# A change to a kernel

A Trainium2 kernel in raw Bass. Each change is traced through the code before it is run; then its result is given, and at the end why.

## The inputs

The reference program's inputs, by name, type and shape:

~~~text
x: float32 [6250, 256]
src: int32 [100000]
dst: int32 [100000]
L0_gnn_Wsrc: float32 [256, 256]
L0_gnn_bsrc: float32 [256]
L0_gnn_Wdst: float32 [256, 256]
L0_gnn_bdst: float32 [256]
L0_gnn_Wval: float32 [256, 256]
L0_gnn_bval: float32 [256]
L0_gnn_attn: float32 [1, 8, 32]
L0_mix_kln_weight: float32 [8, 1, 32]
L0_mix_kln_bias: float32 [8, 1, 32]
L0_mix_vln_weight: float32 [8, 1, 32]
L0_mix_vln_bias: float32 [8, 1, 32]
L0_ffn_Wr: float32 [256, 8]
L0_ffn_br: float32 [8]
L0_ffn_W1: float32 [8, 256, 512]
L0_ffn_b1: float32 [8, 512]
L0_ffn_W2: float32 [8, 512, 256]
L0_ffn_b2: float32 [8, 256]
L0_ffn_gamma: float32 [256]
L0_ffn_beta: float32 [256]
~~~

## The kernel

This version passes the check below. Parts that the changes do not touch are left out, as marked.

~~~python
import concourse.bass as bass
from concourse import mybir
from concourse.alu_op_type import AluOpType as ALU
from contextlib import ExitStack
FP32 = mybir.dt.float32
I32 = mybir.dt.int32
U32 = mybir.dt.uint32
I16 = mybir.dt.int16
ACT = mybir.ActivationFunctionType
AX = mybir.AxisListType
N_NODES, N_EDGES, D, HEADS, EXPERTS, FF = 6250, 100000, 256, 8, 8, 512
P = 128
HC = D // HEADS
NT = -(-N_NODES // P)
NP = NT * P
G = 7
NG = NT // G
CHUNKS = P // HEADS
BLOCKS = -(-N_EDGES // (CHUNKS * P))
ET = CHUNKS * BLOCKS
EP = ET * P
CE = BLOCKS * P
U = 16
H = 4
# ... lines 25 to 27 left out
MSG = D + HEADS
PAD_NODE = NP - 1
FAR = 1e37
LN_EPS, MIX_EPS = 1e-5, 1e-5
# ... lines 32 to 35 left out
C_IDENT, C_BLOCK, C_IOTA = 0, P, 2 * P
# ... lines 37 to 40 left out
C_END = C_ONE + 1
# ... lines 42 to 45 left out
class Steps:
    def __init__(self, eng, sem):
        self.eng, self.sem, self.base, self.k, self.i, self.n = eng, sem, 0, 0, None, 0
    def done(self, ins):
        ins.then_inc(self.sem, 1)
        self.k += 1
    def value(self):
        return self.base + self.k if self.i is None else self.i * self.n + (self.base + self.k)
    def link(self, ins):
        self.done(ins)
        self.eng.wait_ge(self.sem, self.value())
    def enter(self, i, n, first):
        self.base, self.k, self.i, self.n = self.base + self.k - first * n, 0, i, n
    def leave(self, last):
        assert self.k == self.n, (self.k, self.n)
        self.base, self.k, self.i = self.base + last * self.n, 0, None
def gps_layer(nc, a, out, dram):
    ctx = ExitStack()
    with ctx:
        def sb(stack, name, shape, dt=FP32):
            return stack.enter_context(nc.sbuf_tensor(name, shape, dt))
        def sem(name):
            return ctx.enter_context(nc.semaphore(name))
        r1 = sb(ctx, "r1", [P, NT * D + 2])
        r2 = sb(ctx, "r2", [P, NT * MSG])
        r3 = sb(ctx, "r3", [P, NT * D])
        const = sb(ctx, "const", [P, C_END])
        rows = sb(ctx, "rows", [P, 3 * D])
        bank01 = ctx.enter_context(nc.psum_tensor("bank01", [P, 2, 512], FP32))
        bank = [bank01[:, 0, :], bank01[:, 1, :]] + [
            ctx.enter_context(nc.psum_tensor(f"bank{i}", [P, 512], FP32)) for i in range(2, 8)]
        ident = const[:, C_IDENT:C_IDENT + P]
        tiles = lambda r: r[:, 0:NT * D].rearrange("p (t d) -> p t d", d=D)
        X, XT_ALL, FDST = tiles(r1), tiles(r2), tiles(r3)
        unsorted = sb(ctx, "unsorted", [1, 1], I32)
        node_phase(nc, ctx, sb, sem, a, dram, X, XT_ALL, FDST, r2, unsorted, const, rows, bank, ident)
        sort_phase(nc, ctx, sb, sem, a, dram, r1, r2, unsorted, const)
        scores = r1[:, 0:ET * HEADS]
        weights = r1[:, ET * HEADS:2 * ET * HEADS]
# ... lines 85 to 92 stand in the diff
        stats = sb(loc, "stats", [P, G, 6])
        aggr = sb(loc, "aggr", [P, G, 2])
        mv = sb(loc, "mv", [P, NT, 2])
        rs = sb(loc, "rs", [P, 4, NT])
        xn = sb(loc, "xn", [P, G, D])
# ... lines 98 to 101 left out
        small = sb(loc, "small", [P, 3, G * HEADS])
# ... lines 103 to 108 left out
        x_loaded, stats_done = sem("x_loaded"), sem("stats_done")
        x_in, w_in, ones_set = sem("x_in"), sem("w_in"), sem("ones_set")
        dve_a, dve_b = sem("dve_a"), sem("dve_b")
        rstd_sq = sem("rstd_sq")
        var_ready = sem("var_ready")
# ... lines 114 to 121 left out
        h_rows = dram["h"].rearrange("(t p) d -> p t d", p=P)
        base_rows = dram["base"].rearrange("(t p) d -> p t d", p=P)
        srow, scol = sem("srow"), sem("scol")
        mu = lambda t: mv[:, bass.ds(t, 1), 0:1].rearrange("p a b -> p (a b)")
        col = lambda k, t: rs[:, k, bass.ds(t, 1)]
# ... lines 127 to 130 left out
        with nc.Block() as block:
            @block.sync
            def _(sp):
                sp.dma_start(line[:, :], a["dst_line"]).then_inc(line_in, 16)
                sp.dma_start(wcat[:, :, :], a["wcat"]).then_inc(w_in, 16)
                sp.dma_start(const[:, :], a["const"]).then_inc(w_in, 16)
                sp.dma_start(rows[:, :], a["proj_bias"].partition_broadcast(P)).then_inc(w_in, 16)
                with sp.Fori(0, NG) as g:
                    sp.dma_start(X[:, bass.ds(g * G, G), :], x_rows[:, bass.ds(g * G, G), :]).then_inc(x_in, 16)
                    sp.wait_ge(x_in, g * 16 + 16)
                    sp.sem_inc(x_loaded, 1)
                for name in TABLES:
                    sp.dma_start(dram["t_" + name], a[name]).then_inc(tables_out, 16)
                sp.wait_ge(tables_out, 16 * len(TABLES))
            @block.gpsimd
            def _(pool):
                pool.memset(z[:, :, :, P:P + 1], 1.0).then_inc(ones_set, 1)
            @block.vector
            def _(dve):
# ... lines 150 to 154 left out
                with dve.Fori(0, NG) as g:
# ... lines 156 to 160 left out
                    dve.sem_inc(stats_done, 1)
# ... lines 162 to 167 left out
                dve.tensor_scalar(rs[:, 0, :], var, LN_EPS, None, ALU.add).then_inc(var_ready, 1)
# ... lines 169 to 172 left out
                dve.tensor_scalar(rs[:, 3, :], rs[:, 3, :], LN_EPS, None, ALU.add).then_inc(var_ready, 1)
# ... lines 174 to 178 left out
            def _(pe):
                pe.wait_ge(fall, 2)
                pe.wait_ge(w_in, 48)
                pe.matmul(bank[0][0:1, 0:1], most, const[0:LINES, C_ONE:C_ONE + 1], start=True, stop=True
                          ).then_inc(fall_sum, 1)
            @block.scalar
            def _(act):
                act.wait_ge(var_ready, 1)
                act.activation(rs[:, 2, :], rs[:, 0, :], ACT.Sqrt).then_inc(rstd_sq, 1)
                act.wait_ge(var_ready, 2)
                act.activation(rs[:, 2, :], rs[:, 3, :], ACT.Sqrt).then_inc(rstd_sq, 1)
# ... lines 190 to 192 left out
        with nc.Block() as block:
            @block.vector
            def _(dve):
                st = Steps(dve, dve_b)
                def evac(g, us):
                    for u in us:
# ... lines 199 to 203 left out
                        dve.scalar_tensor_tensor(pj[:, s, :], b[0][:, :], col(1, g * G + u), rows[:, 0:2 * D],
                                                 ALU.mult, ALU.add).then_inc(pj_ready, 1)
                        dve.scalar_tensor_tensor(FDST[:, bass.ds(g * G + u, 1), :].rearrange("p a d -> p (a d)"),
                                                 b[1][:, 0:D], col(1, g * G + u), rows[:, 2 * D:3 * D],
                                                 ALU.mult, ALU.add).then_inc(proj_done, 1)
                def group(g, before):
                    first = isinstance(g, int) and g == 0
# ... lines 211 to 213 left out
                    for u in range(G):
                        t = g * G + u
                        dve.tensor_scalar(xn[:, u, :], X[:, bass.ds(t, 1), :].rearrange("p a d -> p (a d)"),
                                          mu(t), col(0, t), ALU.subtract, ALU.mult).then_inc(xn_ready, 1)
# ... lines 218 to 223 left out
                    dve.scalar_tensor_tensor(heads(dz), bc(small[:, 0, :]), -1.0 / HC, heads(xn),
                                             ALU.mult, ALU.add).then_inc(dz_ready, 1)
                    before(range(4, 6))
                    dve.wait_ge(sq_ready, g + 1)
                    dve.tensor_reduce(small[:, 1, :], heads(sq), AX.X, ALU.add).then_inc(ss_ready, 1)
# ... lines 229 to 250 left out
            def _(act):
                def group(g):
                    first = isinstance(g, int) and g == 0
# ... lines 254 to 273 left out
            def _(pool):
                with pool.Fori(0, NG) as g:
                    pool.wait_ge(xt_ready, g * 4 + 4)
                    pool.tensor_copy(XT_ALL[:, bass.ds(g * G, G), :], xt[:, :, :]).then_inc(xt_kept, 1)
            @block.tensor
            def _(pe):
# ... lines 280 to 286 left out
                def group(g, before):
                    first = isinstance(g, int) and g == 0
# ... lines 289 to 339 left out
            def _(sp):
                sp.dma_start(kvw[:, :], a["mix_rows"].partition_broadcast(P)).then_inc(kvin, 16)
                sp.dma_start(kvc[:, :], a["mix_cols"]).then_inc(kvin, 16)
                with sp.Fori(0, NG) as g:
                    sp.wait_ge(base_ready, g * G + G)
                    sp.dma_start(base_rows[:, bass.ds(g * G, G), :], hst[:, :, :]).then_inc(base_stored, 16)
                sp.wait_ge(base_stored, NG * 16)
# ... lines 347 to 368 left out
                def group(g):
                    if not isinstance(g, int):
                        dve.wait_ge(base_stored, g * 16)
                    for u in range(G):
                        dve.wait_ge(mix_in_psum, g * G + (u + 1))
                        dve.tensor_tensor(hst[:, u, :], bank[2 + u % 4][:, 0:D],
                                          X[:, bass.ds(g * G + u, 1), :].rearrange("p a d -> p (a d)"),
                                          ALU.add).then_inc(base_ready, 1)
# ... lines 377 to 380 left out
            def _(act):
                act.activation(xt[:, :, :], XT_ALL[:, 0:G, :], ACT.Copy).then_inc(xt_again, 1)
                with act.Fori(1, NG) as g:
                    act.wait_ge(mix_in_psum, g * G)
                    act.activation(xt[:, :, :], XT_ALL[:, bass.ds(g * G, G), :], ACT.Copy).then_inc(xt_again, 1)
# ... lines 386 to 391 left out
                def group(g):
                    pe.wait_ge(xt_again, g + 1)
                    for u in range(G):
                        if not (isinstance(g, int) and u < 4):
                            pe.wait_ge(base_ready, g * G + reuse(u, 4))
                        for f in range(2):
                            last = pe.matmul(bank[2 + u % 4][:, f * P:(f + 1) * P], xt[:, u, f * P:(f + 1) * P],
                                             kv[:, f, :], start=True, stop=True)
                        last.then_inc(mix_in_psum, 1)
# ... lines 401 to 421 left out
def sort_phase(nc, ctx, sb, sem, a, dram, r1, r2, unsorted, const):
    with ExitStack() as loc:
        dst = sb(loc, "so_dst", [P, ET], I32)
        src = sb(loc, "so_src", [P, ET], I32)
# ... lines 426 to 527 left out
def score_phase(nc, ctx, sb, sem, a, dram, FDST, scores, r2, const, rows, bank, ident):
    with ExitStack() as loc:
        src = sb(loc, "src", [P, ET], I32)
# ... lines 531 to 553 left out
            def _(sp):
                sp.dma_start(src[:, :], dram["t_src_t"]).then_inc(in_s, 16)
                sp.dma_start(dline[:, :], dram["t_dst_line"][:, 1:1 + LW]).then_inc(in_s, 16)
                sp.dma_start(dlast[0:1, :], dram["t_dst_last"]).then_inc(in_s, 16)
                sp.dma_start(attn[:, 0:D], a["attn"].partition_broadcast(P)).then_inc(in_s, 16)
                sp.dma_start(attn[:, D:2 * D], a["attn"].partition_broadcast(P)).then_inc(in_s, 16)
                sp.wait_ge(d16, 1)
                sp.dma_start(d16_line, dline16[:, :]).then_inc(d16_out, 16)
                sp.wait_ge(d16_out, 16)
            @block.vector
            def _(dve):
                dve.wait_ge(in_s, 80)
                dve.tensor_copy(dline16[:, :], dline[:, :]).then_inc(d16, 1)
                dve.tensor_scalar(dlast[0:1, :], dlast[0:1, :], 7, None, ALU.arith_shift_right).then_inc(dl, 1)
        def dtile(eng, s):
            return eng.value_load(dlast[0:1, bass.ds(s, 1)], min_val=0, max_val=NT - 1)
        with nc.Block() as block:
            @block.gpsimd
            def _(pool):
                def rnd(i):
                    first = isinstance(i, int)
# ... lines 575 to 589 left out
            def _(sp):
                def rnd(i):
                    first = isinstance(i, int)
# ... lines 593 to 657 left out
            def _(pe):
# ... lines 659 to 661 left out
                def rnd(i):
                    first = isinstance(i, int)
                    for q in range(Q):
# ... lines 665 to 669 left out
                        def pair(d, start, k):
                            pe.wait_ge(oht_ready, d + (s + 1))
                            for u in us:
                                ins = pe.matmul(dest(u), oht[:, hf, k, (u % H) * P:(u % H + 1) * P],
# ... lines 674 to 703 left out
def softmax_phase(nc, ctx, sb, sem, dram, r2, r3, scores, r1, bank, ident, weights):
    with ExitStack() as loc:
# ... lines 706 to 711 left out
        sc = r3[:, 0:CE]
# ... lines 713 to 721 left out
            def _(sp):
                for h in range(HEADS):
                    sp.dma_start(dst_c[h * CHUNKS:(h + 1) * CHUNKS, :], dram["t_dst_chunks"]).then_inc(in_c, 16)
            @block.scalar
            def _(act):
                def group(g):
                    if not isinstance(g, int):
                        act.wait_ge(tin, g * 2)
                    for u in range(G):
                        act.activation(stage[:, u, :].rearrange("p (h j) -> p h j", h=HEADS),
                                       sc4[:, bass.ds(g * G + u, 1), :, :].rearrange("p a h j -> p (a h) j"),
                                       ACT.Copy).then_inc(staged, 1)
                group(0)
                with act.Fori(1, NG) as g:
                    group(g)
            @block.tensor
            def _(pe):
                def group(g):
                    for k in range(2):
                        if not isinstance(g, int):
                            pe.wait_ge(tout, g * 2 + (k - 1))
                        n = 4 - k
                        pe.wait_ge(staged, g * G + (4 * k + n))
                        for u in range(n):
                            last = pe.transpose(bank[k][:, u * P:(u + 1) * P], stage[:, 4 * k + u, :], ident)
                        last.then_inc(tin, 1)
# ... lines 748 to 796 left out
        with nc.Block() as block:
            @block.vector
            def _(dve):
                def group(g):
                    if not isinstance(g, int):
                        dve.wait_ge(wps, g * 2)
                    sl = bass.ds(g * G * P, G * P)
                    dve.tensor_tensor(stage[:, :, :].rearrange("p u q -> p (u q)"), sc[:, sl], top[:, sl],
                                      ALU.subtract).then_inc(sub, 1)
                    for k in range(2):
                        n = 4 - k
                        dve.wait_ge(wps, g * 2 + (k + 1))
                        for u in range(n):
                            ins = dve.tensor_copy(
                                w4[:, bass.ds(g * G + 4 * k + u, 1), :, :].rearrange("p a h j -> p (a h) j"),
                                bank[k][:, u * P:(u + 1) * P].rearrange("p (h j) -> p h j", h=HEADS))
                        ins.then_inc(wev, 1)
# ... lines 814 to 817 left out
            def _(act):
                def group(g):
                    act.wait_ge(sub, g + 1)
                    if not isinstance(g, int):
                        act.wait_ge(wps, g * 2)
                    act.activation(stage2[:, :, :], stage[:, :, :], ACT.Exp).then_inc(ex, 1)
                group(0)
                with act.Fori(1, NG) as g:
                    group(g)
            @block.tensor
            def _(pe):
                def group(g):
                    pe.wait_ge(ex, g + 1)
                    for k in range(2):
                        if not isinstance(g, int):
                            pe.wait_ge(wev, g * 2 + (k - 1))
                        for u in range(4 - k):
                            last = pe.transpose(bank[k][:, u * P:(u + 1) * P], stage2[:, 4 * k + u, :], ident)
                        last.then_inc(wps, 1)
                group(0)
                with pe.Fori(1, NG) as g:
                    group(g)
def message_phase(nc, ctx, sb, sem, a, dram, weights, r2, r3, const, bank01):
    with ExitStack() as loc:
# ... lines 842 to 848 left out
        acc = r2[:, :].rearrange("p (t m) -> p t m", m=MSG)
# ... lines 850 to 856 left out
        with nc.Block() as block:
            @block.sync
            def _(sp):
                sp.dma_start(dst[:, :], dram["t_dst_t"]).then_inc(in_m, 16)
                sp.dma_start(dlast[0:1, :], dram["t_dst_last"]).then_inc(in_m, 16)
            @block.vector
            def _(dve):
                dve.wait_ge(in_m, 32)
                dve.tensor_copy(dstf[:, :], dst[:, :])
                dve.memset(zero[:, :], 0.0)
                dve.memset(msg[:, :, :], 0.0)
                dve.tensor_scalar(dlast[0:1, :], dlast[0:1, :], 7, None, ALU.arith_shift_right).then_inc(dl2, 1)
        def dtile(eng, s):
            return eng.value_load(dlast[0:1, bass.ds(s, 1)], min_val=0, max_val=NT - 1)
        with nc.Block() as block:
            @block.sync
            def _(sp):
                def rnd(i):
                    for q in range(Q):
                        if not isinstance(i, int):
                            sp.wait_ge(msg_ready, i * Q + (q + 1 - Q))
                        sp.dma_start(fv[:, q * H:q * H + H, :],
                                     fv_rows[:, bass.ds(i * U + q * H, H), :]).then_inc(fv_in[q], 16)
                rnd(0)
                with sp.Fori(1, ROUNDS) as i:
                    rnd(i)
            @block.scalar
            def _(act):
                cur = act.alloc_register("cur_s2a")
                act.reg_mov(cur, 0)
                with act.Fori(0, ROUNDS) as i:
                    for q in range(Q):
# ... lines 889 to 891 left out
                        act.activation(msg[:, q % 2 * H:q % 2 * H + H, D:MSG],
                                       weights[:, bass.ds(s * H * HEADS, H * HEADS)].rearrange(
                                           "p (u h) -> p u h", h=HEADS), ACT.Copy).then_inc(wcol, 1)
                        def extra_pair(d):
                            act.wait_ge(oh_used, d + s)
                            act.activation(acc[:, bass.ds(d - 1, 1), :].rearrange("p a m -> p (a m)"),
                                           sums(d - 1), ACT.Copy).then_inc(flushed, 1)
                        pair_loop(act, cur, None, last, lambda d: None, extra_pair)
                act.wait_ge(oh_used, ET // H + NT - 1)
                act.activation(acc[:, NT - 1, :], sums(NT - 1), ACT.Copy).then_inc(flushed, 1)
            @block.vector
            def _(dve):
# ... lines 904 to 906 left out
                def rnd(i):
                    first = isinstance(i, int)
                    for q in range(Q):
# ... lines 910 to 913 left out
                        if q >= 2 or not first:
                            dve.wait_ge(oh_used, dve.snap(prev, min_val=0, max_val=NT - 1) + (s - 1))
                        wt = weights[:, bass.ds(s * H * HEADS, H * HEADS)].rearrange(
                            "p (u h) -> p u h", h=HEADS).unsqueeze(3).to_broadcast([P, H, HEADS, HC])
                        dve.tensor_tensor(msg[:, us, 0:D].rearrange("p u (h c) -> p u h c", c=HC),
                                          fv[:, q * H:q * H + H, :].rearrange("p u (h c) -> p u h c", c=HC), wt,
                                          ALU.mult).then_inc(msg_ready, 1)
# ... lines 921 to 935 left out
            def _(pe):
# ... lines 937 to 939 left out
                with pe.Fori(0, ROUNDS) as i:
                    for q in range(Q):
# ... lines 942 to 944 left out
                        def pair(d, start, k):
                            pe.wait_ge(oh_ready, d + (s + 1))
                            for u in range(H):
                                ins = pe.matmul(sums(d), oh[:, hf, k, u, :], msg[:, hf * H + u, :],
                                                start=start and u == 0, stop=True, skip_group_check=True)
                            ins.then_inc(oh_used, 1)
                        def extra_pair(d):
# ... lines 952 to 1007 stand in the diff
    with ExitStack() as loc:
        stats = sb(loc, "stats_f", [P, G, 6])
        aggr = sb(loc, "aggr_f", [P, G, 2])
        mv = sb(loc, "mv_f", [P, NT, 2])
        rs = sb(loc, "rs_f", [P, 2, NT])
        wr = sb(loc, "wr", [P, 2, EXPERTS])
        ones = sb(loc, "ones", [P, P])
        br = sb(loc, "br", [1, EXPERTS])
        w1 = sb(loc, "w1", [P, 2, 2, FF])
        w2 = sb(loc, "w2", [P, 2, FC, D])
        b1 = sb(loc, "b1", [P, 2, FC])
        b2 = sb(loc, "b2", [P, 2, D])
        b2c = sb(loc, "b2c", [P, D])
        gb = sb(loc, "gb", [P, 2, D])
        rt = sb(loc, "rt", [1, 12, 8])
        rti = sb(loc, "rti", [1, 8], U32)
        mrow = sb(loc, "mrow", [1, D])
# ... lines 1025 to 1067 stand in the diff
        col = lambda k, t: rs[:, k, bass.ds(t, 1)]
        mu = lambda t: mv[:, bass.ds(t, 1), 0:1].rearrange("p a b -> p (a b)")
# ... lines 1070 to 1077 stand in the diff
                    for u in range(G):
# ... lines 1079 to 1087 stand in the diff
                dve.wait_ge(mc, 1)
                st.link(dve.tensor_copy(mcol[:, :], bank[7][:, 0:2]))
                dve.tensor_copy(mcol[:, :], mcol[:, :]).then_inc(mr, 1)
                dve.wait_ge(mc, 2)
                r = lambda k: rt[:, k, :]
                r1c = lambda k, c: rt[:, k, c:c + 1]
                st.link(dve.tensor_tensor(r(0), bank[5][0:1, 0:EXPERTS], br[:, :], ALU.add))
                def softmax(src, n, dst, k):
                    st.link(dve.tensor_reduce(r1c(k, 0), rt[:, src, 0:n], AX.X, ALU.max))
                    dve.tensor_scalar(rt[:, dst, 0:n], rt[:, src, 0:n], r1c(k, 0), None, ALU.subtract).then_inc(exs, 1)
                    count[0] += 1
                    dve.wait_ge(exd, count[0])
                    st.link(dve.tensor_reduce(r1c(k, 1), rt[:, dst, 0:n], AX.X, ALU.add))
                    st.link(dve.reciprocal(r1c(k, 2), r1c(k, 1)))
# ... lines 1102 to 1107 left out
                st.link(dve.tensor_tensor(r(4), r(3), r(1), ALU.mult))
# ... lines 1109 to 1115 left out
                dve.wait_ge(ex_in, 8 * 16)
                for e in range(2):
                    st.link(dve.tensor_scalar(w2[:, e, :, :], w2[:, e, :, :], wb[:, e:e + 1], None, ALU.mult))
                st.link(dve.tensor_scalar(b2c[:, :], b2[:, 0, :], wb[:, 0:1], None, ALU.mult))
                st.link(dve.scalar_tensor_tensor(b2c[:, :], b2[:, 1, :], wb[:, 1:2], b2c[:, :], ALU.mult, ALU.add))
# ... lines 1121 to 1130 stand in the diff
                        n = min(2, G - 2 * k)
                        pe.wait_ge(xs_ready, g * G + (2 * k + n))
                        if not (first and k < 2):
                            pe.wait_ge(t_ev, g * 4 + (k - 1))
                        for u in range(n):
                            for f in range(2):
                                last = pe.transpose(bank[k % 2][:, (2 * u + f) * P:(2 * u + f + 1) * P],
                                                    xs[:, 2 * k + u, f * P:(f + 1) * P], ident)
                        last.then_inc(t_ps, 1)
                    for u in range(G):
                        one = const[:, C_REAL:C_REAL + 1] if stop and u == G - 1 else ones[:, 0:1]
                        last = pe.matmul(bank[6][0:1, 0:D], one, xs[:, u, :],
# ... lines 1143 to 1149 left out
                for f in range(2):
                    last = pe.matmul(bank[7][:, f:f + 1], mrow[0:1, f * P:(f + 1) * P], ones[0:1, 0:1],
                                     start=True, stop=True)
                last.then_inc(mc, 1)
                pe.wait_ge(mr, 2)
                for f in range(2):
                    last = pe.matmul(bank[5][0:1, 0:EXPERTS], mcol[:, f:f + 1], wr[:, f, :], start=f == 0, stop=f == 1)
                last.then_inc(mc, 1)
                pe.wait_ge(wbp, 1)
# ... lines 1159 to 1175 stand in the diff
                    one = lambda v: v[bass.ds(x, 1)]
                    sp.dma_start(w1[:, e, :, :], one(a["w1"]).rearrange("a p k f -> p (a k) f")).then_inc(ex_in, 16)
                    sp.dma_start(w2[:, e, :, :], one(a["w2"]).rearrange("a p k f -> p (a k) f")).then_inc(ex_in, 16)
                    sp.dma_start(b1[:, e, :], one(a["b1"]).rearrange("a p k -> p (a k)")).then_inc(ex_in, 16)
                    sp.dma_start(b2[:, e, :], one(a["b2"]).rearrange("a d -> (a d)").partition_broadcast(P)
# ... lines 1181 to 1187 stand in the diff
        with nc.Block() as block:
            @block.tensor
            def _(pe):
                def group(g):
                    first = isinstance(g, int) and g == 0
                    n = 0
                    for e in range(2):
                        for c in range(FC):
                            for q in range(2):
                                t0, nt = (0, 4) if q == 0 else (4, 3)
                                if not (first and n < 4):
                                    pe.wait_ge(act_done, g * (4 * FC) + (n - 3))
# ... lines 1200 to 1206 left out
                    pe.wait_ge(act_done, g * (4 * FC) + 4 * FC)
                    for u in range(G):
                        if not (first and u < 4):
                            pe.wait_ge(o_ready, g * G + reuse(u, 4))
                        for m in range(2 * FC):
                            last = pe.matmul(bank[4 + u % 4][:, 0:D], gt[:, m, u * P:(u + 1) * P],
                                             w2[:, m // FC, m % FC, :], start=m == 0, stop=m == 2 * FC - 1)
                        last.then_inc(y_ps, 1)
                group(0)
                with pe.Fori(1, NG) as g:
# ... lines 1217 to 1222 stand in the diff
                    n = 0
# ... lines 1224 to 1229 stand in the diff
                                               ACT.Gelu, bias=b1[:, e, c:c + 1]).then_inc(act_done, 1)
                                n += 1
# ... lines 1232 to 1237 stand in the diff
                    v = x1[:, bass.ds(t, 1), :].rearrange("p a d -> p (a d)")
# ... lines 1239 to 1244 stand in the diff
                        dve.tensor_tensor(v, v, b2c[:, :], ALU.add).then_inc(add_b, 1)
                    for u in range(G):
                        v = xf[:, bass.ds(g * G + u, 1), :].rearrange("p a d -> p (a d)")
# ... lines 1248 to 1289 stand in the diff
           L0_mix_kln_weight, L0_mix_kln_bias, L0_mix_vln_weight, L0_mix_vln_bias, L0_ffn_Wr, L0_ffn_br, L0_ffn_W1,
           L0_ffn_b1, L0_ffn_W2, L0_ffn_b2, L0_ffn_gamma, L0_ffn_beta):
    import numpy as np
    import concourse.bacc as bacc
    from concourse.bass_utils import run_bass_kernel_spmd as run
# ... lines 1295 to 1298 left out
    src_p = np.concatenate([A(src), np.zeros(EP - N_EDGES, np.int32)])
    around = np.concatenate([np.int32([-1]), dst_p, np.int32([NP])])
    iota = np.arange(P, dtype=np.float32)
    const = np.zeros((P, C_END), np.float32)
# ... lines 1303 to 1342 left out
    dram = {name: nc.dram_tensor(f"s_{name}", shape, dt, kind=kind).ap() for name, shape, dt in (
# ... lines 1344 to 1351 left out
~~~

## The check

Each version is built for the chip and then run in the instruction-level simulator with its race detector on. The run must end, and the outputs must be finite and agree with the reference within bounds. A version can fail by a data race, a semaphore race, a deadlock, NaN or inf, wrong values, a read of memory that it has not written, or a refusal by the build. The simulator fills memory that was never written with NaN and refuses most reads of bytes that still belong to an earlier tile.

## Change 1, to the kernel above

~~~diff
--- before.py
+++ after.py
@@ -85,8 +85,7 @@
         score_phase(nc, ctx, sb, sem, a, dram, FDST, scores, r2, const, rows, bank, ident)
         softmax_phase(nc, ctx, sb, sem, dram, r2, r3, scores, r1, bank, ident, weights)
         message_phase(nc, ctx, sb, sem, a, dram, weights, r2, r3, const, bank01)
-        combine_phase(nc, ctx, sb, sem, dram, r2, tiles(r3))
-        ffn_phase(nc, ctx, sb, sem, a, out, tiles(r3), r1, r2, const, bank, ident)
+        ffn_phase(nc, ctx, sb, sem, a, dram, out, tiles(r3), r1, r2, const, bank, ident)
 def node_phase(nc, ctx, sb, sem, a, dram, X, XT_ALL, FDST, r2, unsorted, const, rows, bank, ident):
     with ExitStack() as loc:
         wcat = sb(loc, "wcat", [P, 2, 3 * D])
@@ -952,56 +951,7 @@
                             pe.wait_ge(flushed, d)
                             pair(d, True, 1)
                         pair_loop(pe, cur, None, last, lambda d: pair(d, False, 0), extra_pair)
-def combine_phase(nc, ctx, sb, sem, dram, r2, x1):
-    with ExitStack() as loc:
-        acc = r2[:, :].rearrange("p (t m) -> p t m", m=MSG)
-        base = sb(loc, "base_g", [P, G, D])
-        hh = sb(loc, "hh", [P, G, D])
-        den = sb(loc, "den", [P, G, HEADS])
-        rec = sb(loc, "rec", [P, G, HEADS])
-        pre = sb(loc, "pre", [P, G, D])
-        sl = sb(loc, "sl", [P, G, D])
-        in_b, in_h, dvc, pre_ready, sl_ready, x1_ready = (
-            sem("in_b"), sem("in_h"), sem("dvc"), sem("pre_ready"), sem("sl_ready"), sem("x1_ready"))
-        h_rows = dram["h"].rearrange("(t p) d -> p t d", p=P)
-        base_rows = dram["base"].rearrange("(t p) d -> p t d", p=P)
-        with nc.Block() as block:
-            @block.sync
-            def _(sp):
-                def group(g):
-                    if not isinstance(g, int):
-                        sp.wait_ge(x1_ready, g)
-                    sp.dma_start(base[:, :, :], base_rows[:, bass.ds(g * G, G), :]).then_inc(in_b, 16)
-                    sp.dma_start(hh[:, :, :], h_rows[:, bass.ds(g * G, G), :]).then_inc(in_h, 16)
-                group(0)
-                with sp.Fori(1, NG) as g:
-                    group(g)
-            @block.vector
-            def _(dve):
-                st = Steps(dve, dvc)
-                with dve.Fori(0, NG) as g:
-                    st.enter(g, 2 + G, 0)
-                    st.link(dve.tensor_scalar(den[:, :, :], acc[:, bass.ds(g * G, G), D:MSG], 1e-30, None, ALU.max))
-                    st.link(dve.reciprocal(rec[:, :, :], den[:, :, :]))
-                    for u in range(G):
-                        ins = dve.tensor_tensor(
-                            pre[:, u, :].rearrange("p (h c) -> p h c", c=HC),
-                            acc[:, bass.ds(g * G + u, 1), 0:D].rearrange("p a (h c) -> p (a h) c", c=HC),
-                            rec[:, u, :].unsqueeze(2).to_broadcast([P, HEADS, HC]), ALU.mult)
-                        st.done(ins) if u < G - 1 else st.link(ins)
-                    dve.wait_ge(in_h, g * 16 + 16)
-                    dve.tensor_tensor(pre[:, :, :], pre[:, :, :], hh[:, :, :], ALU.add).then_inc(pre_ready, 1)
-                    dve.wait_ge(sl_ready, g + 1)
-                    dve.wait_ge(in_b, g * 16 + 16)
-                    dve.tensor_tensor(x1[:, bass.ds(g * G, G), :], base[:, :, :], sl[:, :, :], ALU.add
-                                      ).then_inc(x1_ready, 1)
-                    st.leave(NG)
-            @block.scalar
-            def _(act):
-                with act.Fori(0, NG) as g:
-                    act.wait_ge(pre_ready, g + 1)
-                    act.activation(sl[:, :, :], pre[:, :, :], ACT.Silu).then_inc(sl_ready, 1)
-def ffn_phase(nc, ctx, sb, sem, a, out, x1, r1, r2, const, bank, ident):
+def ffn_phase(nc, ctx, sb, sem, a, dram, out, x1, r1, r2, const, bank, ident):
     xf = r1[:, 0:NT * D].rearrange("p (t d) -> p t d", d=D)
     xft = r2[:, 0:NT * D].rearrange("p (t f q) -> p f t q", f=2, q=P)
     FC = FF // P
@@ -1025,43 +975,28 @@
         mcol = sb(loc, "mcol", [P, 2])
         wb = sb(loc, "wb", [P, 2])
         gt = sb(loc, "gt", [P, 2 * FC, G * P])
-        xs = gt[:, 0:2, :].rearrange("p a b -> p (a b)").rearrange("p (u d) -> p u d", d=D)
+        slot = lambda k: gt[:, 2 * k:2 * k + 2, :].rearrange("p a b -> p (a b)").rearrange("p (u d) -> p u d", d=D)
+        xs, base, hh, pre = slot(0), slot(1), slot(2), slot(3)
+        sl = w1[:, :, :, :].rearrange("p e k f -> p (e k f)")[:, 0:G * D].rearrange("p (u d) -> p u d", d=D)
+        den = sb(loc, "den", [P, G, HEADS])
+        rec = sb(loc, "rec", [P, G, HEADS])
+        acc = r2[:, :].rearrange("p (t m) -> p t m", m=MSG)
+        h_rows = dram["h"].rearrange("(t p) d -> p t d", p=P)
+        base_rows = dram["base"].rearrange("(t p) d -> p t d", p=P)
         stats_done = sem("stats_done_f")
         w_in, dva, dvb, var_ready, sd = sem("w_in_f"), sem("dva"), sem("dvb"), sem("var_f"), sem("sd_f")
-        def stats_pass(dve, st, src, wait):
-            with dve.Fori(0, NG) as g:
-                st.enter(g, 2 * G + 1, 0)
-                wait(g)
-                for u in range(G):
-                    ins = dve.bn_stats(stats[:, u, :], src[:, bass.ds(g * G + u, 1), :].rearrange("p a d -> p (a d)"))
-                    st.done(ins) if u < G - 1 else st.link(ins)
-                dve.sem_inc(stats_done, 1)
-                for u in range(G):
-                    ins = dve.bn_aggr(aggr[:, u, :], stats[:, u, :])
-                    st.done(ins) if u < G - 1 else st.link(ins)
-                st.link(dve.tensor_copy(mv[:, bass.ds(g * G, G), :], aggr[:, :, :]))
-                st.leave(NG)
-        with nc.Block() as block:
-            @block.sync
-            def _(sp):
-                sp.dma_start(wr[:, :, :], a["wr"]).then_inc(w_in, 16)
-                sp.dma_start(br[:, :], a["br"]).then_inc(w_in, 16)
-                sp.dma_start(gb[:, 0, :], a["gamma"].partition_broadcast(P)).then_inc(w_in, 16)
-                sp.dma_start(gb[:, 1, :], a["beta"].partition_broadcast(P)).then_inc(w_in, 16)
-                sp.wait_ge(w_in, 64)
-            @block.vector
-            def _(dve):
-                st = Steps(dve, dva)
-                dve.memset(ones[:, :], 1.0)
-                stats_pass(dve, st, x1, lambda g: None)
-                dve.tensor_scalar(rs[:, 0, :], mv[:, :, 1:2].rearrange("p t o -> p (t o)"), LN_EPS, None,
-                                  ALU.add).then_inc(var_ready, 1)
-                dve.wait_ge(sd, 1)
-                st.link(dve.reciprocal(rs[:, 0, :], rs[:, 1, :]))
-            @block.scalar
-            def _(act):
-                act.wait_ge(var_ready, 1)
-                act.activation(rs[:, 1, :], rs[:, 0, :], ACT.Sqrt).then_inc(sd, 1)
+        def row_stats(dve, st, src, g):
+            dve.sem_inc(stats_done, 1)
+            for u in range(G):
+                ins = dve.bn_stats(stats[:, u, :], src[:, bass.ds(g * G + u, 1), :].rearrange("p a d -> p (a d)"))
+                st.done(ins) if u < G - 1 else st.link(ins)
+            dve.sem_inc(stats_done, 1)
+            for u in range(G):
+                ins = dve.bn_aggr(aggr[:, u, :], stats[:, u, :])
+                st.done(ins) if u < G - 1 else st.link(ins)
+            st.link(dve.tensor_copy(mv[:, bass.ds(g * G, G), :], aggr[:, :, :]))
+        in_b, in_h, dvc, pre_ready, sl_ready, x1_ready, ones_set = (
+            sem("in_b"), sem("in_h"), sem("dvc"), sem("pre_ready"), sem("sl_ready"), sem("x1_ready"), sem("ones_set_f"))
         xs_ready, t_ps, t_ev, kept, sum_done = sem("xs_ready"), sem("t_ps"), sem("t_ev"), sem("kept"), sem("sum_done")
         mr, mc, lg, exs, exd, wbd, wbp = sem("mr"), sem("mc"), sem("lg"), sem("exs"), sem("exd"), sem("wbd"), sem("wbp")
         idx_ready, ex_in, w2_ready = sem("idx_ready"), sem("ex_in"), sem("w2_ready")
@@ -1070,8 +1005,33 @@
         with nc.Block() as block:
             @block.vector
             def _(dve):
-                def group(g):
-                    if not isinstance(g, int):
+                dve.memset(ones[:, :], 1.0).then_inc(ones_set, 1)
+                sa, sc = Steps(dve, dvc), Steps(dve, dva)
+                def combine(g):
+                    first = isinstance(g, int) and g == 0
+                    sa.enter(g, 3, 0)
+                    sa.link(dve.tensor_scalar(den[:, :, :], acc[:, bass.ds(g * G, G), D:MSG], 1e-30, None, ALU.max))
+                    sa.link(dve.reciprocal(rec[:, :, :], den[:, :, :]))
+                    if not first:
+                        dve.wait_ge(sl_ready, g)
+                    sa.link(dve.tensor_tensor(
+                        pre[:, :, :].rearrange("p t (h c) -> p t h c", c=HC),
+                        acc[:, bass.ds(g * G, G), 0:D].rearrange("p t (h c) -> p t h c", c=HC),
+                        rec[:, :, :].unsqueeze(3).to_broadcast([P, G, HEADS, HC]), ALU.mult))
+                    dve.wait_ge(in_h, g * 16 + 16)
+                    dve.tensor_tensor(pre[:, :, :], pre[:, :, :], hh[:, :, :], ALU.add).then_inc(pre_ready, 1)
+                    sa.leave(0)
+                    sa.base = 0
+                def norm(g):
+                    first = isinstance(g, int) and g == 0
+                    sc.enter(g, 2 * G + 2, 0)
+                    dve.wait_ge(x1_ready, g + 1)
+                    row_stats(dve, sc, x1, g)
+                    dve.tensor_scalar(rs[:, 0, bass.ds(g * G, G)], aggr[:, :, 1:2].rearrange("p t o -> p (t o)"),
+                                      LN_EPS, None, ALU.add).then_inc(var_ready, 1)
+                    dve.wait_ge(sd, g + 1)
+                    sc.link(dve.reciprocal(rs[:, 0, bass.ds(g * G, G)], rs[:, 1, bass.ds(g * G, G)]))
+                    if not first:
                         dve.wait_ge(t_ps, g * 4)
                         dve.wait_ge(kept, g)
                         dve.wait_ge(sum_done, g)
@@ -1079,9 +1039,15 @@
                         t = g * G + u
                         dve.tensor_scalar(xs[:, u, :], x1[:, bass.ds(t, 1), :].rearrange("p a d -> p (a d)"),
                                           mu(t), col(0, t), ALU.subtract, ALU.mult).then_inc(xs_ready, 1)
-                group(0)
-                with dve.Fori(1, NG) as g:
-                    group(g)
+                    sc.leave(0)
+                    sc.base = 0
+                combine(0)
+                combine(1)
+                norm(0)
+                with dve.Fori(2, NG) as g:
+                    combine(g)
+                    norm(g - 1)
+                norm(NG - 1)
                 st = Steps(dve, dvb)
                 dve.wait_ge(sum_done, NG)
                 dve.tensor_scalar(mrow[:, :], bank[6][0:1, 0:D], 1.0 / N_NODES, None, ALU.mult).then_inc(mr, 1)
@@ -1121,10 +1087,14 @@
             @block.gpsimd
             def _(pool):
                 with pool.Fori(0, NG) as g:
-                    pool.wait_ge(xs_ready, g * G + G)
-                    pool.tensor_copy(xf[:, bass.ds(g * G, G), :], xs[:, :, :]).then_inc(kept, 1)
+                    pool.wait_ge(sl_ready, g + 1)
+                    pool.wait_ge(in_b, g * 16 + 16)
+                    pool.tensor_tensor(x1[:, bass.ds(g * G, G), :], base[:, :, :], sl[:, :, :], ALU.add
+                                       ).then_inc(x1_ready, 1)
             @block.tensor
             def _(pe):
+                pe.wait_ge(ones_set, 1)
+                pe.wait_ge(w_in, 64)
                 def group(g, start, stop):
                     first = isinstance(g, int) and start
                     for k in range(4):
@@ -1159,17 +1129,44 @@
                 pe.matmul(bank[4][:, 0:2], ones[0:1, :], rt[:, 10, 0:2], start=True, stop=True).then_inc(wbd, 1)
             @block.scalar
             def _(act):
-                with act.Fori(0, NG) as g:
+                def silu(g):
+                    if not isinstance(g, int):
+                        act.wait_ge(x1_ready, g)
+                    act.wait_ge(pre_ready, g + 1)
+                    act.activation(sl[:, :, :], pre[:, :, :], ACT.Silu).then_inc(sl_ready, 1)
+                def norm(g):
+                    act.wait_ge(var_ready, g + 1)
+                    act.activation(rs[:, 1, bass.ds(g * G, G)], rs[:, 0, bass.ds(g * G, G)], ACT.Sqrt).then_inc(sd, 1)
                     for k in range(4):
                         n = min(2, G - 2 * k)
                         act.wait_ge(t_ps, g * 4 + (k + 1))
                         act.activation(r2[:, bass.ds((g * G + 2 * k) * D, n * D)], bank[k % 2][:, 0:n * D],
                                        ACT.Copy).then_inc(t_ev, 1)
+                    act.activation(xf[:, bass.ds(g * G, G), :], xs[:, :, :], ACT.Copy).then_inc(kept, 1)
+                silu(0)
+                with act.Fori(1, NG) as g:
+                    silu(g)
+                    norm(g - 1)
+                norm(NG - 1)
                 for c, (dst, n) in enumerate(((1, EXPERTS), (5, EXPERTS), (8, 2))):
                     act.wait_ge(exs, c + 1)
                     act.activation(rt[:, dst, 0:n], rt[:, dst, 0:n], ACT.Exp).then_inc(exd, 1)
             @block.sync
             def _(sp):
+                def rows_in(g):
+                    if not isinstance(g, int):
+                        sp.wait_ge(pre_ready, g)
+                    sp.dma_start(hh[:, :, :], h_rows[:, bass.ds(g * G, G), :]).then_inc(in_h, 16)
+                    if not isinstance(g, int):
+                        sp.wait_ge(x1_ready, g)
+                    sp.dma_start(base[:, :, :], base_rows[:, bass.ds(g * G, G), :]).then_inc(in_b, 16)
+                rows_in(0)
+                sp.dma_start(wr[:, :, :], a["wr"]).then_inc(w_in, 16)
+                sp.dma_start(br[:, :], a["br"]).then_inc(w_in, 16)
+                sp.dma_start(gb[:, 0, :], a["gamma"].partition_broadcast(P)).then_inc(w_in, 16)
+                sp.dma_start(gb[:, 1, :], a["beta"].partition_broadcast(P)).then_inc(w_in, 16)
+                with sp.Fori(1, NG) as g:
+                    rows_in(g)
                 sp.wait_ge(idx_ready, 1)
                 for e in range(2):
                     x = sp.value_load(rti[0:1, e:e + 1], min_val=0, max_val=EXPERTS - 1)
@@ -1181,7 +1178,8 @@
                                  ).then_inc(ex_in, 16)
                 sp.wait_ge(ex_in, 8 * 16)
         up, act_done, y_ps, o_ready, x1b, dvf = sem("up"), sem("act_done"), sem("y_ps"), sem("o_ready"), sem("x1b"), sem("dvf")
-        add_b = sem("add_b")
+        add_b, o1, out_ready, stored = sem("add_b"), sem("o1"), sem("out_ready"), sem("stored")
+        o_rows = out.rearrange("(t p) d -> p t d", p=P)
         Q = G * P // 2
         xft3 = r2[:, 0:NT * D].rearrange("p (t f q) -> p f t q", f=2, q=P)
         HT = 2 * FC * 4
@@ -1217,6 +1215,9 @@
                     group(g)
             @block.scalar
             def _(act):
+                def root(g):
+                    act.wait_ge(var_ready, g + (NG + 1))
+                    act.activation(rs[:, 1, bass.ds(g * G, G)], rs[:, 0, bass.ds(g * G, G)], ACT.Sqrt).then_inc(sd, 1)
                 def group(g):
                     if not isinstance(g, int):
                         act.wait_ge(y_ps, g * G)
@@ -1224,6 +1225,8 @@
                     for e in range(2):
                         for c in range(FC):
                             for q in range(2):
+                                if n == 2 * FC and not isinstance(g, int):
+                                    root(g - 1)
                                 t0, nt = (0, 4) if q == 0 else (4, 3)
                                 act.wait_ge(up, g * (4 * FC) + (n + 1))
                                 act.activation(gt[:, e * FC + c, t0 * P:(t0 + nt) * P], bank[n % 4][:, 0:nt * P],
@@ -1232,6 +1235,7 @@
                 group(0)
                 with act.Fori(1, NG) as g:
                     group(g)
+                root(NG - 1)
             @block.gpsimd
             def _(pool):
                 with pool.Fori(0, NT) as t:
@@ -1239,6 +1243,7 @@
                     pool.tensor_tensor(v, v, gb[:, 1, :], ALU.add).then_inc(x1b, 1)
             @block.vector
             def _(dve):
+                st = Steps(dve, dvf)
                 with dve.Fori(0, NG) as g:
                     for u in range(G):
                         v = xf[:, bass.ds(g * G + u, 1), :].rearrange("p a d -> p (a d)")
@@ -1248,42 +1253,31 @@
                         dve.wait_ge(add_b, g * G + (u + 1))
                         dve.wait_ge(y_ps, g * G + (u + 1))
                         dve.tensor_tensor(v, bank[4 + u % 4][:, 0:D], v, ALU.add).then_inc(o_ready, 1)
-                st = Steps(dve, dvf)
-                stats_pass(dve, st, xf, lambda g: dve.wait_ge(o_ready, NT))
-                dve.tensor_scalar(rs[:, 0, :], mv[:, :, 1:2].rearrange("p t o -> p (t o)"), LN_EPS, None,
-                                  ALU.add).then_inc(var_ready, 1)
-        o1, out_ready, stored = sem("o1"), sem("out_ready"), sem("stored")
-        o_rows = out.rearrange("(t p) d -> p t d", p=P)
-        with nc.Block() as block:
-            @block.scalar
-            def _(act):
-                act.activation(rs[:, 1, :], rs[:, 0, :], ACT.Sqrt).then_inc(sd, 1)
-            @block.vector
-            def _(dve):
-                dve.wait_ge(sd, 2)
-                dve.reciprocal(rs[:, 0, :], rs[:, 1, :]).then_inc(o1, 1)
-                dve.wait_ge(o1, 1)
-                def group(g):
-                    if not isinstance(g, int):
-                        dve.wait_ge(stored, g * 16)
+                    st.enter(g, 2 * G + 2, 0)
+                    dve.wait_ge(o_ready, g * G + G)
+                    row_stats(dve, st, xf, g)
+                    dve.tensor_scalar(rs[:, 0, bass.ds(g * G, G)], aggr[:, :, 1:2].rearrange("p t o -> p (t o)"),
+                                      LN_EPS, None, ALU.add).then_inc(var_ready, 1)
+                    dve.wait_ge(sd, g + (NG + 1))
+                    st.link(dve.reciprocal(rs[:, 0, bass.ds(g * G, G)], rs[:, 1, bass.ds(g * G, G)]))
                     for u in range(G):
                         t = g * G + u
-                        dve.scalar_tensor_tensor(xs[:, u, :], xf[:, bass.ds(t, 1), :].rearrange("p a d -> p (a d)"),
-                                                 mu(t), gb[:, 0, :], ALU.subtract, ALU.mult).then_inc(o1, 1)
+                        v = xf[:, bass.ds(t, 1), :].rearrange("p a d -> p (a d)")
+                        dve.scalar_tensor_tensor(v, v, mu(t), gb[:, 0, :], ALU.subtract, ALU.mult).then_inc(o1, 1)
+                    dve.wait_ge(x1b, g * G + G)
                     for u in range(G):
                         t = g * G + u
-                        dve.wait_ge(o1, g * G + (u + 2))
-                        dve.scalar_tensor_tensor(xs[:, u, :], xs[:, u, :], col(0, t),
+                        v = xf[:, bass.ds(t, 1), :].rearrange("p a d -> p (a d)")
+                        dve.wait_ge(o1, t + 1)
+                        dve.scalar_tensor_tensor(v, v, col(0, t),
                                                  x1[:, bass.ds(t, 1), :].rearrange("p a d -> p (a d)"),
                                                  ALU.mult, ALU.add).then_inc(out_ready, 1)
-                group(0)
-                with dve.Fori(1, NG) as g:
-                    group(g)
+                    st.leave(0)
             @block.sync
             def _(sp):
                 with sp.Fori(0, NG) as g:
                     sp.wait_ge(out_ready, g * G + G)
-                    sp.dma_start(o_rows[:, bass.ds(g * G, G), :], xs[:, :, :]).then_inc(stored, 16)
+                    sp.dma_start(o_rows[:, bass.ds(g * G, G), :], xf[:, bass.ds(g * G, G), :]).then_inc(stored, 16)
                 sp.wait_ge(stored, NG * 16)
 DEBUG = False
 def kernel(x, src, dst, L0_gnn_Wsrc, L0_gnn_bsrc, L0_gnn_Wdst, L0_gnn_bdst, L0_gnn_Wval, L0_gnn_bval, L0_gnn_attn,
~~~

### Trace

**Step 1, the hunks in order.**
- Driver: `combine_phase` goes, and `ffn_phase` gains `dram`.
- The `combine_phase` body is removed, with its six semaphores and its six SBUF tensors.
- `xs, base, hh, pre` become slots 0 to 3 of `gt`, and `sl` lies over `w1`. `den` and `rec` are new.
- `stats_pass` and the first FFN block go. `row_stats` and `ones_set` arrive.
- Vector: `combine(g)` and `norm(g)` are interleaved.
- GpSimd: the `xf` copy becomes the `x1` add. PE gains waits on `ones_set` and `w_in`.
- Scalar: `silu`, then `norm` (Sqrt, evacuations into `r2`, copy into `xf`). Sync: `rows_in` and the four weight loads.
- Last block: `root(g)`, statistics inside the group loop, output in place in `xf`, and the store from `xf`. The fourth block is gone.

**Step 2, shapes and aliases.** `gt` is [P, 8, 896]. A slot is 2*896 = 1792 = 7*256 elements, so four slots fill it exactly and are disjoint. `w1` holds 2*2*512 = 2048 elements, and `sl` takes 1792. Do the expert loads into `w1` overwrite a live `sl`? They follow `sp.wait_ge(idx_ready, 1)`. Routing comes after `dve.wait_ge(sum_done, NG)`, which needs `norm(6)`, which waited `x1_ready` 7. That is the last GpSimd read of `sl`, so no overlap remains. `gt` is next written by Gelu in the following block.

**Step 3, space.** `r1`, `r2`, `r3` and `rows` take 50184+51744+50176+3072 = 155176 bytes per partition. The FFN tensors of the old code are, in order of declaration: 168+56+392+392+64+512+32+8192+8192+32+2048+1024+2048+384+32+1024+8+8+28672 = 53280. `den` and `rec` add 224 each, giving 208904. The Trainium skill gives about 208 KiB usable, which leaves about 4,000 bytes for `const`, `unsorted` and padding. `C_ONE`, from which `C_END` is computed, is left out, but `C_IOTA` starts at column 256, so three 128-column blocks would be about 1.5 KiB. The total cannot be closed exactly; nothing printed shows an overflow.

**Step 4, step counters.** `combine` has three links and enters with n = 3. With g = 0 the values are 1, 2, 3; after `sa.leave(0)` and `sa.base = 0`, g = 1 gives 4, 5, 6. `norm` counts 7 + 7 + 1 + 1 = 16 = 2*G + 2, so the assertion in `leave` holds. Its last `bn_stats` link waits g*16+7 and its reciprocal g*16+16. For `norm(g - 1)` at g = 2 the base is 1*16, following `norm(0)`'s 16. The final block's `st` also counts 16 per trip.

**Step 5, combine's buffers.** Can `pre` be overwritten while Silu reads it? `dve.wait_ge(sl_ready, g)` precedes the rewrite, and that count also implies that the earlier add finished. `hh` is reloaded after `pre_ready` g, and `base` after `x1_ready` g. Each load is thus issued only once its predecessor's full sixteen increments were waited for, so `in_h` and `in_b` never hold two transfers in flight. `sl` is rewritten after `act.wait_ge(x1_ready, g)`. `den` and `rec` are each consumed by a linked instruction before the next trip writes them. The four-dimensional multiply has three free dimensions, the same rank as the message multiply on this engine, and all operands are FP32 in SBUF. GpSimd's new add touches only SBUF, which suits the rule that it has no PSUM access.

**Step 6, does `r2` get destroyed early?** Scalar `norm(g)` writes `r2` up to column (g+1)*1792, while `acc` group j starts at j*1848. For g = 0 the write covers 0 to 1792; group 1 starts at 1848. For g = 3 it ends at 7168; group 4 starts at 7392. For g = 6 it ends at 12544, and every combine is done. Groups up to g must have been read: `combine(g)` links its last `acc` read before `norm(g)` raises `var_ready`, for which the Scalar engine waits. Later groups lie above the write, so the in-place compaction is ordered.

**Step 7, deadlock in the first loop.** Vector runs combine 0, combine 1, norm 0.
- `combine(1)` needs `sl_ready` 1 from `silu(0)`, and `in_h` 32, issued after `pre_ready` 1. Both come.
- GpSimd add 0 needs `sl_ready` 1 and `in_b` 16. It feeds `silu(1)` and `norm(0)`.
- Scalar then does `norm(0)`: `var_ready` 1, `sd` 1, then `t_ps` 1 to 4 from PE after `xs_ready`.
- Middle trip g = 4: `combine(4)` needs `sl_ready` 4 from `silu(3)`, which precedes Scalar's `norm(2)`. Vector's `norm(3)` waits `kept` 3, `t_ps` 12 and `sum_done` 3, all for group 2. Scalar reaches `silu(4)` only after `norm(2)`, and its `pre_ready` 5 is already given.
- Last: both engines end with `norm(6)`, whose `x1_ready` 7 and `var_ready` 7 are met.

No cycle appears.

**Step 8, norm's data.** `aggr` is read by `tensor_scalar` without a link. The next `bn_aggr` follows `dve.wait_ge(sd, g + 1)`, which Scalar raises only after `var_ready`, so the read is over. Reciprocal overwrites `rs[:, 0]` after the same wait. Does the Scalar copy of `xs` wait for all seven rows? It follows `t_ps` g*4+4, and PE's k = 3 waits `xs_ready` g*7+7, so yes. `kept` then guards the next `xs`, alongside `sum_done`.

**Step 9, waits lost with the removed block.** `ones` is now written in the block that reads it; PE waits `ones_set` 1. `wr` is covered by PE's `w_in` 64. `br` is read by Vector after `mc` 2, which PE raises after that wait. `gb` is read only in the next block. `in_b`, `dvc` and the other moved names had their old allocations removed, so none repeats in the printed lines.

**Step 10, the last block's cycle.** After group 0, Vector raises `var_ready` 8 and waits `sd` 8. Scalar gives it in `group(1)` at n = 8, half of 16. Before that, Scalar needs `y_ps` 7 and `up` 17 to 24. PE's y matmuls for u = 4 to 6 need `o_ready` 1 to 3, raised before Vector blocks. PE's up matmuls of group 1 need only `act_done`. So `root(0)` is reached. The last trip is served by `root(NG - 1)`: `var_ready` 14, `sd` 14 = 6+8.

**Step 11, in-place output.** `o1` now starts at zero and counts t+1, matching `dve.wait_ge(o1, t + 1)`. `x1` is read after `x1b` g*7+7, the new wait that replaces the block boundary. The first in-place write follows linked `bn_stats` reads of the same `xf` rows. The store waits `out_ready` g*7+7, and group g's `xf` is not written again. PE reads `r2`, not `xf`, so no reader is disturbed.

**Step 12, weighing.** No race, unmet wait or unwritten read was found. The riskiest new access is Scalar's write into `r2` over `acc`; 1792 against 1848 columns and the linked `combine(g)` close it. The hidden size of `const` is the main residue. The version is expected to pass.

Verdict before the run: it passes the check (chance of passing: 88 in 100).

### Result

The version passed the check.

## Why change 1 passed

A near version failed with a data race:

~~~text
RaceCondition: Single-core race (core 0)
READ(rs_f) without proper synchronization with prior op WRITE(rs_f) which is DVE instruction #2174, but this READ is only synchronized with DVE instructions through #2173.
Prior Instruction I-6616 : DVE Reciprocal wait:S[sd_f]>=2 out=[dt.float32@rs_f_set:[[98, 128], [1, 49]]] in=[dt.float32@rs_f_set+49:[[98, 128], [1, 49]]]  update:S[o1]++1
Current Instruction I-6612 : ACT Activation out=[dt.float32@rs_f_set+49:[[98, 128], [1, 49]]] in=[dt.float32@rs_f_set:[[98, 128], [1, 49]], 0, 1, 0] func=ActivationFunctionType.Sqrt  update:S[sd_f]++1
~~~

From that version to this one (the hunks that bear on the fault; 4 others are left out):

~~~diff
--- before.py
+++ after.py
@@ -1225,4 +1216,7 @@
             @block.scalar
             def _(act):
+                def root(g):
+                    act.wait_ge(var_ready, g + (NG + 1))
+                    act.activation(rs[:, 1, bass.ds(g * G, G)], rs[:, 0, bass.ds(g * G, G)], ACT.Sqrt).then_inc(sd, 1)
                 def group(g):
                     if not isinstance(g, int):
@@ -1232,4 +1226,6 @@
                         for c in range(FC):
                             for q in range(2):
+                                if n == 2 * FC and not isinstance(g, int):
+                                    root(g - 1)
                                 t0, nt = (0, 4) if q == 0 else (4, 3)
                                 act.wait_ge(up, g * (4 * FC) + (n + 1))
@@ -1240,4 +1236,5 @@
                 with act.Fori(1, NG) as g:
                     group(g)
+                root(NG - 1)
             @block.gpsimd
             def _(pool):
@@ -1256,40 +1254,29 @@
                         dve.wait_ge(y_ps, g * G + (u + 1))
                         dve.tensor_tensor(v, bank[4 + u % 4][:, 0:D], v, ALU.add).then_inc(o_ready, 1)
-                st = Steps(dve, dvf)
-                stats_pass(dve, st, xf, lambda g: dve.wait_ge(o_ready, NT))
-                dve.tensor_scalar(rs[:, 0, :], mv[:, :, 1:2].rearrange("p t o -> p (t o)"), LN_EPS, None,
-                                  ALU.add).then_inc(var_ready, 1)
-        o1, out_ready, stored = sem("o1"), sem("out_ready"), sem("stored")
-        o_rows = out.rearrange("(t p) d -> p t d", p=P)
-        with nc.Block() as block:
-            @block.scalar
-            def _(act):
-                act.activation(rs[:, 1, :], rs[:, 0, :], ACT.Sqrt).then_inc(sd, 1)
-            @block.vector
-            def _(dve):
-                dve.wait_ge(sd, 2)
-                dve.reciprocal(rs[:, 0, :], rs[:, 1, :]).then_inc(o1, 1)
-                dve.wait_ge(o1, 1)
-                def group(g):
-                    if not isinstance(g, int):
-                        dve.wait_ge(stored, g * 16)
+                    st.enter(g, 2 * G + 2, 0)
+                    dve.wait_ge(o_ready, g * G + G)
+                    row_stats(dve, st, xf, g)
+                    dve.tensor_scalar(rs[:, 0, bass.ds(g * G, G)], aggr[:, :, 1:2].rearrange("p t o -> p (t o)"),
+                                      LN_EPS, None, ALU.add).then_inc(var_ready, 1)
+                    dve.wait_ge(sd, g + (NG + 1))
+                    st.link(dve.reciprocal(rs[:, 0, bass.ds(g * G, G)], rs[:, 1, bass.ds(g * G, G)]))
                     for u in range(G):
                         t = g * G + u
-                        dve.scalar_tensor_tensor(xs[:, u, :], xf[:, bass.ds(t, 1), :].rearrange("p a d -> p (a d)"),
-                                                 mu(t), gb[:, 0, :], ALU.subtract, ALU.mult).then_inc(o1, 1)
+                        v = xf[:, bass.ds(t, 1), :].rearrange("p a d -> p (a d)")
+                        dve.scalar_tensor_tensor(v, v, mu(t), gb[:, 0, :], ALU.subtract, ALU.mult).then_inc(o1, 1)
+                    dve.wait_ge(x1b, g * G + G)
                     for u in range(G):
                         t = g * G + u
-                        dve.wait_ge(o1, g * G + (u + 2))
-                        dve.scalar_tensor_tensor(xs[:, u, :], xs[:, u, :], col(0, t),
+                        v = xf[:, bass.ds(t, 1), :].rearrange("p a d -> p (a d)")
+                        dve.wait_ge(o1, t + 1)
+                        dve.scalar_tensor_tensor(v, v, col(0, t),
                                                  x1[:, bass.ds(t, 1), :].rearrange("p a d -> p (a d)"),
                                                  ALU.mult, ALU.add).then_inc(out_ready, 1)
-                group(0)
-                with dve.Fori(1, NG) as g:
-                    group(g)
+                    st.leave(0)
             @block.sync
             def _(sp):
                 with sp.Fori(0, NG) as g:
                     sp.wait_ge(out_ready, g * G + G)
-                    sp.dma_start(o_rows[:, bass.ds(g * G, G), :], xs[:, :, :]).then_inc(stored, 16)
+                    sp.dma_start(o_rows[:, bass.ds(g * G, G), :], xf[:, bass.ds(g * G, G), :]).then_inc(stored, 16)
                 sp.wait_ge(stored, NG * 16)
 DEBUG = False
~~~

The easiest place to break is the second use of `sd`. The Scalar engine's `norm` raises it once per group, so it stands at 7 when the last block begins.

The near version kept `dve.wait_ge(sd, 2)` before its final reciprocal over all of `rs[:, 0, :]`. That count fitted the kernel before the change, where one Sqrt raised `sd` in the first FFN block and one in the last. The near version's first FFN block is not printed; if its `norm` left `sd` at 7 as here, the wait holds nothing back. Its message shows this: I-6616, the Reciprocal with `wait:S[sd_f]>=2`, writes the `rs_f` half that I-6612, the Sqrt, reads, and nothing orders the two.

Here Vector waits `dve.wait_ge(sd, g + (NG + 1))`, 8 to 14. The seven earlier increments cannot meet it; only `root` of the same group can. `root` first waits `act.wait_ge(var_ready, g + (NG + 1))`, so it reads the new variance. The rule comes from the code and the message: a threshold on a semaphore used before must exceed what the earlier uses left.

Nor does the wait lock up: `root(g - 1)` sits at n = 8 of the next group's 16 Gelus, and `root(NG - 1)` serves the last. What the near version would give on a chip was not run.

The trace in hindsight. The forecast was right. Step 10 decided it, with `sd` 8 given by `root(0)` and `sd` 14 by `root(NG - 1)`. It did not say that `sd` enters that block at 7, the fact the near version broke on, and step 12 ranked the write into `r2` over `acc` as riskier.



Step 10's `o_ready` 1 to 3 rests on `reuse`, which is not printed. "need only `act_done`" in step 10 and "PE reads `r2`, not `xf`" in step 11 rest on the left-out up matmuls. The pass settles step 3's doubt: with 208904 bytes counted, `const` and the rest still fitted the build.

To carry over. When one wait on a semaphore becomes a wait per group, recount every later threshold on that semaphore, and check that increments left from the earlier use cannot meet it.
